# A change to a kernel

A Trainium2 kernel in raw Bass. Each change is traced through the code before it is run; then its result is given, and at the end why.

## The inputs

From the reference program:

~~~python
kernel_name = 'mk_gnn_resnorm_d1_gnn_r8_697fc6'
~~~

The reference program's inputs, by name, type and shape:

~~~text
x: float32 [6250, 256]
src: int32 [100000]
dst: int32 [100000]
L0_gnn_Wq: float32 [256, 256]
L0_gnn_bq: float32 [256]
L0_gnn_Wk: float32 [256, 256]
L0_gnn_bk: float32 [256]
L0_gnn_Wv: float32 [256, 256]
L0_gnn_bv: float32 [256]
L0_gnn_Wp: float32 [256, 256]
L0_gnn_bp: float32 [256]
L0_gnn_ln_g: float32 [256]
L0_gnn_ln_b: float32 [256]
L0_gnn_W1: float32 [1024, 256]
L0_gnn_b1: float32 [1024]
L0_gnn_W2: float32 [256, 1024]
L0_gnn_b2: float32 [256]
~~~

## The kernel

This version passes the check below. Parts that the changes do not touch are left out, as marked.

~~~python
import concourse.bass as bass
from concourse import mybir
from contextlib import ExitStack
P = 128
C, H = 256, 8
HD = C // H
HIDDEN = 4 * C
KC = C // P
FC = HIDDEN // P
ACC = C + H
TILES = 4
SLOTS = 8
HALF_TURN = SLOTS // 2
# ... lines 14 to 19 stand in the diff
CLIP = 10.0
SCALE = float(HD) ** -0.5
EPS = 1e-5
ROOT_SHARE = float(C) ** -0.5
ROOT_STEPS = 3 + 3 + 5 + 1
NORM_STEPS = 2 + ROOT_STEPS
ROOT_MAGIC = float(0x5F3759DF)
NO_NODE = 1 << 20
SB = 2 * P
# ... lines 29 to 34 left out
X_TILE = TILES - 1
# ... lines 36 to 39 left out
IOTA_COL = 2 * TILES * H
GENERAL_STEPS = 15 + FC + 2 * NORM_STEPS
def configure(nodes, edges):
    global NODES, EDGES, BATCHES, PAIRS, TURNS, HALVES, EDGE_COLS, FULL_TILES, REST
    global UNITS, ROWS, SUPERBLOCKS, FIRST_ROWS, WINDOWS, CHECKED, Q_UNITS, Q_CHECKED, LAST_TILES
    global KV_HALVES, LOOPED, LOOP_FROM, X_TURN, X_TILES, X_EARLY
    NODES, EDGES = nodes, edges
    HALVES = -(-edges // (P * HALF))
    BATCHES = HALVES * HALF // TILES
    PAIRS = BATCHES // 2
    TURNS = -(-(BATCHES + 3) // SLOTS)
# ... lines 51 to 55 left out
    X_TILES += [divmod(2 * p + 5, SLOTS) + (X_TILE,) for p in range(X_ODD)]
    X_TILES += [(turn, X_SLOT, X_TILE) for turn in range(TURNS) if x_turn(turn)]
    EDGE_COLS = BATCHES * TILES
    FULL_TILES, REST = divmod(edges, P)
    UNITS = max(-(-(nodes + STORE_ROWS) // SB), EARLY_Q)
    Q_UNITS = EARLY_Q + TURNS - 1
    Q_CHECKED = (PAIRS - 2) // 4
    ROWS = UNITS * SB
    KV_HALVES = sum(kv_halves(u) for u in range(UNITS))
    SUPERBLOCKS = -(-nodes // SB)
# ... lines 66 to 76 left out
def x_tiles(turn, i):
    if not isinstance(turn, int):
        return (X_TILE,) if i == X_SLOT else ()
    return tuple(t for u, b, t in X_TILES if (u, b) == (turn, i))
# ... lines 81 to 84 left out
def kv_done(turn, i):
    if isinstance(turn, int):
        return sum(16 * (TILES - len(x_tiles(u, i))) for u in range(turn + 1))
    each = 16 * (TILES - len(x_tiles(turn, i)))
    return turn * each + (kv_done(LOOP_FROM, i) - LOOP_FROM * each)
configure(6250, 100000)
def gnn_program(nc, xT, x, x_src, w_qkvT, b_kv, wpT, b_rows, ln_gb, w1T, b1, w2T, edge_src, edge_dst, edge_dstT,
                bases, out):
    f32, f32r, i32 = mybir.dt.float32, mybir.dt.float32r, mybir.dt.int32
# ... lines 94 to 96 left out
    agg_dram = nc.dram_tensor("agg_rows", [ROWS, ACC], f32).ap()
    ctx, early = ExitStack(), ExitStack()
    with ctx:
        def sb(name, shape, dt=f32, stack=ctx):
            return stack.enter_context(nc.sbuf_tensor(name, shape, dt))
        def sem(name):
            return ctx.enter_context(nc.semaphore(name))
        iota_row = sb("iota_row", [P, P])
# ... lines 105 to 122 left out
        general_flag = sb("general_flag", [1, 1], i32)
        bases_sb = sb("bases_sb", [P, PAIRS + 1], i32)
# ... lines 125 to 128 left out
        least = sb("least", [1, 4])
        slack = sb("slack", [1, PAIRS + CHECKED + Q_CHECKED])
        xg = sb("xg", [P, max(len(X_TILES) - X_EARLY, 1), C])
        xgT = sb("xgT", [P, KC, P])
        x_src_sb = sb("x_src_sb", [P, len(X_TILES)], i32)
        src_sb = sb("src_sb", [P, 4, HALF], i32)
# ... lines 135 to 140 stand in the diff
        acc_sb = sb("acc_sb", [P, 4, ACC])
        agg_in = sb("agg_in", [P, 2, ACC])
        x_in = sb("x_in", [P, 2, C])
        den = sb("den", [P, 2, H])
        rden = sb("rden", [P, 2, H])
        wv = sb("wv", [P, 2, C])
        wvT = sb("wvT", [P, 2 * C])
        x2 = sb("x2", [P, 2, C])
        xx = sb("xx", [P, 2, C])
        hn = sb("hn", [P, 2, C])
        hT = sb("hT", [P, KC, SB])
        hid = sb("hid", [P, FC, SB])
        z = sb("z", [P, 2, C])
        y_out = sb("y_out", [P, 2, C])
        stats = sb("stats", [P, 4, 6])
        mv = sb("mv", [P, 4, 2])
        row_sums = sb("row_sums", [P, 4])
# ... lines 158 to 165 stand in the diff
        beyond = sb("beyond", [P, EDGE_COLS], f32, early)
        parts = sb("parts", [P, 3, PAIR_TILES + 1], f32, early)
        tile_start = sb("tile_start", [P, 2, TILES], f32, early)
        wkv_sb = sb("wkv_sb", [P, 2, KC, 2 * C], f32r, early)
        bkv_sb = sb("bkv_sb", [P, 2 * C], f32, early)
        xT_sb = sb("xT_sb", [P, X_SLOTS, KC, SB], f32, early)
# ... lines 172 to 174 left out
        kv = sb("kv", [P, SLOTS, TILES, 2 * C])
        prod = sb("prod", [P, 2, TILES * C])
        staged = sb("staged", [P, 2, ACC])
        clipped = sb("clipped", [P, 2, TILES * H])
        score = sb("score", [P, 2, TILES * H])
        quad = ctx.enter_context(nc.psum_tensor("quad", [P, 4, 512], f32))
        bank4 = ctx.enter_context(nc.psum_tensor("bank4", [P, 512], f32))
        bank5 = ctx.enter_context(nc.psum_tensor("bank5", [P, 512], f32))
        bank6 = ctx.enter_context(nc.psum_tensor("bank6", [P, 512], f32))
        bank7 = ctx.enter_context(nc.psum_tensor("bank7", [P, 512], f32))
# ... lines 185 to 221 left out
        s_kv = [sem(f"kv_in{t}") for t in range(SLOTS)]
        s_xsrc = sem("x_sources_in")
        s_xe = sem("early_x_rows_in")
        s_xg = sem("x_rows_in")
        s_xrow = sem("x_tile_copied")
        s_xkv = sem("x_kv_ready")
        s_xgT = sem("x_rows_transposed")
        s_xgTc = sem("x_columns_copied")
        s_xkvm = sem("x_rows_projected")
        s_oh = sem("onehots_ready")
        s_ohT = sem("transposed_onehots_ready")
        s_stc = sem("sums_staged")
        s_qe = sem("q_rows_ready")
        s_prod = sem("prod_ready")
        s_score = sem("score_ready")
        s_clip = sem("clipped_ready")
        s_exp = sem("exp_ready")
        s_ev = sem("weighted_ready")
        s_part = sem("tiles_summed")
        s_mrg = sem("pairs_merged")
        s_csel = sem("carry_column_ready")
        s_accc = sem("sums_copied")
        s_aggst = sem("sums_stored")
# ... lines 245 to 277 left out
        g_kv = [sem(f"general_kv_in{i}") for i in range(HALF)]
# ... lines 279 to 294 left out
        s_gate_pool = sem("gate_pool")
# ... lines 296 to 307 left out
        def exists(n, count):
            return 0 <= n < count if isinstance(n, int) else True
# ... lines 310 to 318 left out
        def gathered(n):
            if not isinstance(n, int) or n < SLOTS:
                return TILES
            return sum((n // 2 * PAIR_TILES + 2 * t + n % 2) * P < EDGES for t in range(TILES))
# ... lines 323 to 326 left out
        def general_tiles(eng, window_start=None, group_start=None, tile=None, window_end=None):
            with eng.Fori(0, WINDOWS) as w:
                if window_start:
                    window_start(w)
                with eng.Fori(0, HALVES) as g:
                    if group_start:
                        group_start(w * HALVES + g, g)
                    for i in range(HALF if tile else 0):
                        tile((w * HALVES + g) * HALF + i, w * HALVES + g, i)
# ... lines 336 to 346 left out
        def gather_rows(rows, index):
            return nc.gpsimd.indirect_dma_start(
                out=rows, out_offset=None, in_=kv_dram,
                in_offset=bass.IndirectOffsetOnAxis(ap=index, axis=0))
        def guard_den():
            return nc.vector.tensor_scalar(den[:], agg_in[:, :, C:ACC], 1e-30, None, ALU.max)
# ... lines 353 to 358 left out
        def wv_transposes(bank=bank6):
            for a in range(2):
                for k in range(KC):
                    last = nc.tensor.transpose(bank[:, (a * KC + k) * P:(a * KC + k + 1) * P],
# ... lines 363 to 369 left out
        def out_projection():
            bias_matmul(bank6[:], 0)
            for a in range(2):
                for k in range(KC):
                    last = nc.tensor.matmul(bank6[:, a * C:(a + 1) * C],
# ... lines 375 to 381 left out
        def h_transposes():
            for k in range(KC):
                for a in range(2):
                    last = nc.tensor.transpose(bank7[:, k * SB + a * P:k * SB + (a + 1) * P],
                                               hn[:, a, k * P:(k + 1) * P], ident[:])
            return last
        def scale_hT():
            for k in range(KC):
                last = nc.scalar.activation(hT[:, k], bank7[:, k * SB:(k + 1) * SB], ACT.Identity,
                                            scale=lngb_sb[:, k, 0:1], bias=lngb_sb[:, k, 1:2])
            return last
        def ffn1_pair(pair, bank=bank7):
            for j in range(2):
                f = 2 * pair + j
                for k in range(KC):
                    last = nc.tensor.matmul(bank[:, j * SB:(j + 1) * SB],
# ... lines 398 to 400 left out
        def bias_pair(pair, bank=bank7):
            for j in range(2):
                f = 2 * pair + j
                last = nc.scalar.activation(hid[:, f], bank[:, j * SB:(j + 1) * SB], ACT.Identity,
# ... lines 405 to 408 left out
        def ffn2_part(fs, bank=bank6):
            if fs[0] == 0:
                bias_matmul(bank[:], 2 * C)
            for f in fs:
                for a in range(2):
                    last = nc.tensor.matmul(bank[:, a * C:(a + 1) * C], hid[:, f, a * P:(a + 1) * P],
# ... lines 415 to 419 left out
        def moments(tiles, step):
            rows = [(i, x2[:, i] if i < 2 else z[:, i - 2]) for i in range(tiles.start, tiles.stop)]
            step(*[nc.vector.bn_stats(stats[:, i], v) for i, v in rows])
            nc.vector.sem_inc(s_gate_dve, 1)
            step(*[nc.vector.bn_aggr(mv[:, i], stats[:, i]) for i, v in rows])
        def inverse_roots(tiles, step):
            y, v, half, r, t, shift = (root[:, tiles, c:c + 1] for c in range(6))
            step(nc.vector.tensor_scalar(v, mv[:, tiles, 1:2], EPS, None, ALU.add))
            step(nc.vector.tensor_scalar(half, v, -0.5, None, ALU.mult),
                 nc.vector.tensor_scalar(t.bitcast(i32), v.bitcast(i32), 1, None, ALU.logical_shift_right))
            step(nc.vector.tensor_scalar(y.bitcast(i32), t.bitcast(i32), -1.0, ROOT_MAGIC, ALU.mult, ALU.add))
# ... lines 431 to 438 left out
            step(nc.vector.scalar_tensor_tensor(shift, mv[:, tiles, 0:1], -1.0, y, ALU.mult, ALU.mult))
        def scale_rows(to, rows, first, tiles=range(2)):
            for a in tiles:
                last = nc.scalar.activation(to[:, a], rows[:, a], ACT.Identity, scale=root[:, first + a, 0:1],
                                            bias=root[:, first + a, 5:6])
            return last
        def norm_rows(to, rows, first):
            for a in range(2):
                last = nc.vector.tensor_scalar(to[:, a], rows[:, a], mv[:, first + a, 0:1],
                                               root[:, first + a, 0:1], ALU.subtract, ALU.mult)
            return last
        def node_rows(s, dram, rows):
            if isinstance(s, int) and s == 0:
                return dram[0:FIRST_ROWS, :], rows[0:FIRST_ROWS, 0]
            return dram[bass.ds((s - 1) * SB + FIRST_ROWS, SB), :].rearrange("(a p) n -> p a n", p=P), rows[:]
        def load_sums(s):
            stored, rows = node_rows(s, agg_dram, agg_in)
# ... lines 456 to 464 left out
        def _(sp):
# ... lines 466 to 475 left out
            def load_destination_rows(turn, t):
                cols = bass.ds(turn * (SLOTS * P) + t * (HALF_TURN * P), HALF_TURN * P)
# ... lines 478 to 487 left out
            for h in range(min(4, HALVES)):
                sp.dma_start(src_sb[:, h], edge_src[:, h * HALF:(h + 1) * HALF]).then_inc(s_src[h], 16)
# ... lines 490 to 509 left out
            def pair_base(p):
                sp.sem_inc(s_gate_sp, 1)
                return sp.value_load(bases_sb[0:1, bass.ds(p, 1)], min_val=0, max_val=NODES - 1)
            def load_q_windows(p, slot):
                if exists(p - 4, PAIRS):
                    sp.wait_ge(s_qe, 2 * p - 6)
                base = pair_base(p)
                for i in range(TILES):
                    sp.dma_start(qwin[WIN * i:WIN * (i + 1), slot], q_dram[bass.ds(base + WINDOW_STARTS[i], WIN), :])\
                        .then_inc(s_qwin[slot], 16)
            def load_next_rows(turn, t):
                sp.wait_ge(s_ohT, 4 * turn + 2 * t + 2)
                sp.sem_inc(s_gate_sp, 1)
                load_destination_rows(turn + 1, t)
            def load_sources(turn, parity, t):
                for b in range(4):
                    sp.wait_ge(s_kv[4 * t + b], kv_done(turn, 4 * t + b))
                    sp.sem_inc(s_gate_sp, 1)
                buffer = 2 * parity + t
                sp.dma_start(src_sb[:, buffer], edge_src[:, bass.ds((2 * turn + (4 + t)) * HALF, HALF)])\
                    .then_inc(s_src[buffer], 16)
            def load_q_unit(turn):
                if exists(turn - 1, Q_UNITS - EARLY_Q):
                    sp.wait_ge(f_qm, turn)
                    sp.sem_inc(s_gate_sp, 1)
                sp.dma_start(xq_sb[:], xT[:, bass.ds((turn + EARLY_Q) * SB, SB)].rearrange("(k p) n -> p k n", p=P))\
                    .then_inc(f_xq, 16)
            def store_q_unit(turn):
                sp.wait_ge(f_qb, turn + 1)
                sp.sem_inc(s_gate_sp, 1)
                sp.dma_start(q_dram[bass.ds((turn + EARLY_Q) * SB, SB), :].rearrange("(a p) n -> p a n", p=P), q_next[:])\
                    .then_inc(f_qst, 16)
            def store_sums(p, slot):
                base = pair_base(p)
                sp.wait_ge(s_accc, p + 1)
                if exists(p - 1, PAIRS):
                    sp.sem_inc(s_gate_sp, 1)
                    sp.wait_ge(s_aggst, 16 * p)
                sp.sem_inc(s_gate_sp, 1)
                sp.dma_start(agg_dram[bass.ds(base, STORE_ROWS), :], acc_sb[FIRST_OUT:FIRST_OUT + STORE_ROWS, slot])\
                    .then_inc(s_aggst, 16)
            def load_weights(turn, i):
                if (turn, i) == (0, 5):
                    sp.dma_start(wp_sb[:].rearrange("p (k n) -> p k n", k=KC),
                                 wpT.rearrange("(k p) n -> p k n", p=P)).then_inc(s_wp, 16)
                if (turn, i) in ((0, 7), (1, 1)):
                    k = turn
                    sp.dma_start(w1_sb[:, k * HIDDEN:(k + 1) * HIDDEN], w1T[k * P:(k + 1) * P, :]).then_inc(s_w1, 16)
                if (turn, i) in ((1, 3), (1, 5)):
# ... lines 559 to 562 left out
            def load_node_sums(s):
                sp.wait_ge(s_aggst, 16 * pairs_needed(s))
                if exists(s - 1, SUPERBLOCKS):
                    sp.sem_inc(s_gate_sp, 1)
                    sp.wait_ge(f_wv, s)
                sp.sem_inc(s_gate_sp, 1)
                load_sums(s).then_inc(f_agg, 16)
            def load_node_x(s):
                if exists(s - 1, SUPERBLOCKS):
                    sp.wait_ge(f_xx, s)
                sp.sem_inc(s_gate_sp, 1)
                load_x(s).then_inc(f_x, 16)
            def load_last_x(s):
                sp.wait_ge(f_x, 16 * s)
                sp.wait_ge(f_qst, 16 * (Q_UNITS - EARLY_Q))
                sp.sem_inc(s_gate_sp, 1)
                load_x(s, q_next).then_inc(f_x, 16)
            def store_nodes(s):
                sp.wait_ge(f_out, s + 1)
                if exists(s - 1, SUPERBLOCKS):
                    sp.sem_inc(s_gate_sp, 1)
                    sp.wait_ge(f_st, 16 * s)
                sp.sem_inc(s_gate_sp, 1)
                store_out(s).then_inc(f_st, 16)
            def edges(turn, r, parity):
                for i in range(SLOTS):
                    n = SLOTS * turn + i
                    done = 4 * turn + i // 2 - 2
# ... lines 591 to 594 left out
                    if i % 2 == 1 and exists(done, PAIRS):
                        store_sums(done, (i // 2 + 2) % 4)
# ... lines 597 to 623 left out
            last = SUPERBLOCKS - 1
            load_node_sums(last)
            for s in range(max(TURNS - 4, 0), SUPERBLOCKS - 1):
                store_nodes(s)
            for a in range(2):
                sp.wait_ge(f_out, SUPERBLOCKS + a)
                first = (last - 1) * SB + FIRST_ROWS + a * P
                sp.dma_start(out[first:first + P, :], y_out[:, a]).then_inc(f_st, 16)
            sp.wait_ge(f_st, 16 * (SUPERBLOCKS + 1))
            def general():
                sp.sem_inc(g_turn, 1)
                def window(w):
                    sp.wait_ge(g_turn, w * (HALVES * HALF) + 1)
                    sp.sem_inc(s_gate_sp, 1)
                    sp.dma_start(qwin[:, 0], q_dram[bass.ds(w * P, P), :]).then_inc(g_q, 16)
                def group(n, g):
                    sp.wait_ge(g_turn, n * HALF + 1)
                    sp.sem_inc(s_gate_sp, 1)
                    sp.dma_start(src_sb[:, 0], edge_src[:, bass.ds(g * HALF, HALF)]).then_inc(g_src, 16)
                    sp.dma_start(g_dst_sb[:], edge_dst[:, bass.ds(g * HALF, HALF)]).then_inc(g_dst, 16)
                def store(w):
                    sp.wait_ge(g_turn, (w + 1) * (HALVES * HALF) + 1)
                    sp.sem_inc(s_gate_sp, 1)
                    sp.dma_start(agg_dram[bass.ds(w * P, P), :], acc_sb[:, 0]).then_inc(g_st, 16)
                    sp.wait_ge(g_st, 16 * (w + 1))
                    sp.sem_inc(s_gate_sp, 1)
                general_tiles(sp, window_start=window, group_start=group, window_end=store)
                def nodes(s):
                    if exists(s - 1, SUPERBLOCKS):
                        sp.wait_ge(g_out, 16 * s)
                        sp.sem_inc(s_gate_sp, 1)
# ... lines 655 to 657 left out
                    sp.sem_inc(s_gate_sp, 1)
# ... lines 659 to 663 left out
        def _(pool):
# ... lines 665 to 667 left out
            nc.gpsimd.iota(iota_row[:], [[1, P]], base=0, channel_multiplier=0,
                           allow_small_or_imprecise_dtypes=True).then_inc(s_const, 1)
            nc.gpsimd.iota(iota_col[:], [[0, 1]], base=0, channel_multiplier=1,
                           allow_small_or_imprecise_dtypes=True).then_inc(s_const, 1)
            nc.gpsimd.memset(one_col[:], 1.0).then_inc(s_const, 1)
            nc.gpsimd.iota(node_ends[:], [[SB, CHECKED]], base=FIRST_ROWS, channel_multiplier=0,
                           allow_small_or_imprecise_dtypes=True).then_inc(s_const, 1)
            nc.gpsimd.iota(q_ends[:], [[SB, Q_CHECKED]], base=EARLY_Q * SB - STORE_ROWS, channel_multiplier=0,
                           allow_small_or_imprecise_dtypes=True).then_inc(s_const, 1)
            pool.wait_ge(s_const, 7)
            for i in range(TILES):
                if i:
                    pool.wait_ge(s_placer, i)
                nc.gpsimd.iota(place_row[WIN * i:WIN * (i + 1), :], [[0, 1]], base=WINDOW_STARTS[i],
                               channel_multiplier=1, allow_small_or_imprecise_dtypes=True).then_inc(s_placer, 1)
            nc.gpsimd.memset(one_rows[:].bitcast(f32), 1.0).then_inc(s_const, 1)
            pool.wait_ge(s_ident, 1)
            pool.wait_ge(s_placer, TILES)
            nc.gpsimd.affine_select(out=ident[:], in_=ident[:], compare_op=ALU.not_equal, fill=1.0,
                                    base=0, pattern=[[-1, P]], channel_multiplier=1).then_inc(s_const, 1)
            pool.wait_ge(s_xsrc, 16)
            for k in range(len(X_TILES)):
                pool.wait_ge(s_mm, min(4 + 14 * k // 9, KV_HALVES))
                nc.gpsimd.indirect_dma_start(
                    out=x_rows(k), out_offset=None, in_=x,
                    in_offset=bass.IndirectOffsetOnAxis(ap=x_src_sb[:, k:k + 1], axis=0))\
                    .then_inc(s_xe if k < X_EARLY else s_xg, 16)
            pool.wait_ge(s_chk, 8)
# ... lines 696 to 701 stand in the diff
                    buffer = 2 * parity + i // 4
                    if not exists(n, BATCHES):
                        continue
# ... lines 705 to 715 stand in the diff
                    pool.wait_ge(g_src, 16 * (n + 1))
                def tile(m, n, i):
                    pool.wait_ge(g_turn, m + 1)
                    pool.sem_inc(s_gate_pool, 1)
                    gather_rows(kv[:, 0, 0, :], src_sb[:, 0, i:i + 1]).then_inc(g_kv[i], 16)
                general_tiles(pool, group_start=group, tile=tile)
            on_general(pool, general)
        @block.tensor
        def _(pe):
            def split_matmul(rows, terms):
                passes = [(l[i], r[j]) for i, j in ((0, 0), (0, 1), (1, 0)) for l, r in terms]
                for n, (lhsT, rhs) in enumerate(passes):
                    last = nc.tensor.matmul(rows, lhsT, rhs, start=(n == 0), stop=(n == len(passes) - 1))
                return last
            def first_rows(rows):
# ... lines 731 to 740 left out
                for k in range(KC):
                    last = nc.tensor.matmul(rows, x_lo[k], w_hi[k], start=False, stop=(k == KC - 1))
                return last
# ... lines 744 to 757 left out
            def early_units():
# ... lines 759 to 762 left out
                for e in range(EARLY_Q):
                    n = KV_HALVES + e
                    pe.wait_ge(s_kvb, n - 3)
                    for a in range(2):
                        rows = quad[:, n % 4, a * C:(a + 1) * C]
                        bias_matmul(rows, 6 * C)
                        for k in range(KC):
                            last = nc.tensor.matmul(rows, early_x[e][:, k, a * P:(a + 1) * P], wqkv_in[:, k, 0:C],
                                                    start=False, stop=(k == KC - 1))
                    last.then_inc(s_qm, 1)
            def merge(p, slot):
                pe.wait_ge(s_stc, p + 1)
                pe.wait_ge(s_csel, p + 1)
                nc.tensor.matmul(bank4[:, 0:ACC], place[:, slot % 2], staged[:, slot % 2], start=True, stop=True)\
                    .then_inc(s_mrg, 1)
            def q_rows(n, slot, p, uses):
                pe.wait_ge(s_qwin[slot // 2], 64 * uses)
                pe.wait_ge(s_ohT, p + 1)
                if exists(n - 1, BATCHES):
                    pe.wait_ge(s_prod, n)
                cols = slice(slot % 2 * P, (slot % 2 + 1) * P)
                for i in range(TILES):
                    rows = slice(WIN * i, WIN * (i + 1))
                    last = nc.tensor.matmul(quad[:, i, 0:C], onehotT[rows, slot // 2, cols], qwin[rows, slot // 2],
                                            start=True, stop=True)
                last.then_inc(s_qe, 1)
            def sums(n, slot, p):
                pe.wait_ge(s_ev, n + 1)
                if slot % 2 == 0 and exists(p - 1, PAIRS):
                    pe.wait_ge(s_accc, p)
                for i in range(TILES):
                    last = nc.tensor.matmul(bank4[WIN * i:WIN * (i + 1), 0:ACC],
                                            onehot[:, slot // 2, TILES * (slot % 2) + i, :], ev[:, slot % 4, i],
                                            start=(slot % 2 == 0 and (i > 0 or not exists(p - 1, PAIRS))),
                                            stop=(slot % 2 == 1), skip_group_check=(i == 0))
                last.then_inc(s_part, 1)
            def project_q(turn):
# ... lines 800 to 802 left out
                for a in range(2):
                    bias_matmul(bank6[:, a * C:(a + 1) * C], 6 * C)
                    for k in range(KC):
                        last = nc.tensor.matmul(bank6[:, a * C:(a + 1) * C], xq_sb[:, k, a * P:(a + 1) * P],
                                                wqkv_in[:, k, 0:C], start=False, stop=(k == KC - 1))
                last.then_inc(f_qm, 1)
            def transpose_x(k, rows, bank=bank7, col=0):
                for j in range(KC):
                    last = nc.tensor.transpose(bank[:, col + j * P:col + (j + 1) * P], rows[:, j * P:(j + 1) * P], ident[:])
                last.then_inc(s_xgT, 1)
            def project_x(k, columns, bank=bank7):
                pe.wait_ge(s_xgTc, k + 1)
                bias_matmul(bank[:], 4 * C)
                for j in range(KC):
                    last = nc.tensor.matmul(bank[:], columns[:, j], wqkv_in[:, j, C:3 * C], start=False,
                                            stop=(j == KC - 1))
                last.then_inc(s_xkvm, 1)
            def first_x_tiles():
# ... lines 821 to 823 left out
                transpose_x(2, x_rows(2), bank4, 0)
                project_x(0, hT[:, :, 0:P])
                pe.wait_ge(s_xgTc, X_FIRST)
                project_x(1, hT[:, :, P:SB], bank4)
# ... lines 828 to 855 left out
            def ffn2(s, part):
# ... lines 857 to 864 left out
                last = ffn2_part(F2_PARTS[part])
                if part == 2:
                    last.then_inc(f_f2, 1)
# ... lines 868 to 923 left out
            pe.wait_ge(s_prod, BATCHES)
            ffn2_part(range(FC), quad[:, 1]).then_inc(f_f2, 1)
            pe.wait_ge(f_wv, s + 1)
            pe.wait_ge(s_accc, PAIRS)
            wv_transposes(bank4).then_inc(f_wvT, 1)
# ... lines 929 to 937 left out
            ffn2_part(range(FC // 2), bank4)
            pe.wait_ge(f_tail, FC)
            ffn2_part(range(FC // 2, FC), bank4).then_inc(f_f2, 1)
# ... lines 941 to 944 left out
            pe.wait_ge(s_ev, BATCHES)
            pe.wait_ge(f_x2, s + 1)
            for a, bank in enumerate((bank5, bank6)):
                rows = bank[:, 0:C]
                bias_matmul(rows, 2 * C)
                for f in range(FC):
                    if a == 0:
                        pe.wait_ge(f_tail, FC + f + 1)
                    done = nc.tensor.matmul(rows, hid[:, f, a * P:(a + 1) * P], w2_sb[:, f * C:(f + 1) * C],
                                            start=False, stop=(f == FC - 1))
                done.then_inc(f_f2, 1)
            def general():
                def tile(m, n, i):
                    pe.wait_ge(g_oh, m + 1)
                    nc.tensor.transpose(bank4[:, 0:P], distance[:, 0:P], ident[:]).then_inc(g_ohT, 1)
# ... lines 960 to 963 left out
                    nc.tensor.matmul(bank5[:, 0:ACC], distance[:, 0:P], ev[:, 0, 0], start=True, stop=True)\
                        .then_inc(g_acc, 1)
                def window(w):
                    pe.wait_ge(g_q, 16 * (w + 1))
                    pe.sem_inc(s_gate_pe, 1)
                general_tiles(pe, window_start=window, tile=tile)
                def nodes(s):
                    done = GENERAL_STEPS * s
                    pe.wait_ge(g_node, done + 3)
                    wv_transposes().then_inc(g_node, 1)
                    pe.wait_ge(g_node, done + 5)
                    out_projection().then_inc(g_node, 1)
                    done = done + 8 + NORM_STEPS + 1
                    pe.wait_ge(g_node, done)
                    h_transposes().then_inc(g_node, 1)
                    for pair in range(FC // 2):
                        pe.wait_ge(g_node, done + 2 + 2 * pair)
                        ffn1_pair(pair).then_inc(g_node, 1)
                    pe.wait_ge(g_node, done + 3 + FC)
# ... lines 983 to 986 left out
        def _(act):
            def x_high(u):
# ... lines 989 to 991 left out
                nc.scalar.activation(xT_parts[:, u % 2, 0], xT_sb[:, u % X_SLOTS], ACT.Copy).then_inc(s_xhi, 1)
            def weight_high(t):
                act.wait_ge(s_w[t], 16)
                nc.scalar.activation(wkv_sb[:, 0, t], wqkv_in[:, t, C:3 * C], ACT.Copy).then_inc(s_whi, 1)
# ... lines 996 to 999 left out
            for u in range(1, UNITS):
                x_high(u)
                for e in range(EARLY_Q):
                    if u == min(e + 2, UNITS - 1):
                        nc.scalar.activation(early_x[e], xT_sb[:, e], ACT.Copy).then_inc(s_xq, 1)
                if u == min(BIAS_SPLIT[0], UNITS - 1):
                    act.wait_ge(s_rows, 16 * 3)
                    nc.scalar.activation(bias_rows[0:1], bias_in[:], ACT.Copy).then_inc(s_bias, 1)
            def transposed_onehots(p, slot, uses):
# ... lines 1009 to 1011 left out
                nc.scalar.activation(distance[:], dst_rows[:, slot // 2, slot % 2 * 2 * P:(slot % 2 + 1) * 2 * P],
                                     ACT.Abs, bias=minus_start[:, bass.ds(p, 1)]).then_inc(s_dist, 1)
# ... lines 1014 to 1017 left out
            def exponent(n, slot):
                act.wait_ge(s_clip, n + 1)
                if exists(n - 1, BATCHES):
                    act.wait_ge(s_ev, n)
                if exists(n - 4, BATCHES):
                    act.wait_ge(s_part, n - 3)
                first = EX_COL + slot % 2 * TILES * H
                nc.scalar.activation(bank5[:, first:first + TILES * H], clipped[:, slot % 2], ACT.Exp, scale=SCALE)
                nc.scalar.activation(ev[:, slot % 4, :, C:ACC],
                                     clipped[:, slot % 2].rearrange("p (i h) -> p i h", h=H),
                                     ACT.Exp, scale=SCALE).then_inc(s_exp, 1)
            def stage(p, slot):
                act.wait_ge(s_part, 2 * p + 2)
                if exists(p - 2, PAIRS):
                    act.wait_ge(s_mrg, p - 1)
                nc.scalar.activation(staged[:, slot % 2], bank4[:, 0:ACC], ACT.Copy).then_inc(s_stc, 1)
            def copy_sums(p, slot):
                act.wait_ge(s_mrg, p + 1)
                if exists(p - 4, PAIRS):
                    act.wait_ge(s_aggst, 16 * (p - 3))
                nc.scalar.activation(acc_sb[:, slot], bank4[:, 0:ACC], ACT.Copy).then_inc(s_accc, 1)
            def select_carry(p, slot):
                nc.scalar.activation(place[:, slot % 2, 0:1], carry_all[:, bass.ds(p, 1)], ACT.Copy).then_inc(s_csel, 1)
            def copy_q(turn):
                act.wait_ge(f_qm, turn + 1)
                if exists(turn - 1, Q_UNITS - EARLY_Q):
                    act.wait_ge(f_qst, 16 * turn)
                nc.scalar.activation(q_next[:].rearrange("p a c -> p (a c)"), bank6[:], ACT.Copy).then_inc(f_qb, 1)
            def copy_x_rows(turn):
                k = x_index(turn, X_SLOT)
# ... lines 1048 to 1050 left out
                nc.scalar.activation(distance[:], xg[:, bass.ds(k - X_EARLY, 1), :].rearrange("p k n -> p (k n)"),
                                     ACT.Copy).then_inc(s_xrow, 1)
            def copy_x_columns(k):
                act.wait_ge(s_xgT, k + 1)
                act.wait_ge(s_xkvm, k)
                nc.scalar.activation(xgT[:].rearrange("p k n -> p (k n)"), bank7[:, 0:KC * P], ACT.Copy)\
                    .then_inc(s_xgTc, 1)
            def copy_x_kv(k, batch, tile, bank=bank7):
                turn, i = batch
                act.wait_ge(s_xkvm, k + 1)
                if exists(turn - 1, TURNS):
                    act.wait_ge(s_ev, SLOTS * (turn - 1) + i + 1)
                nc.scalar.activation(kv[:, i, tile, :], bank[:], ACT.Copy).then_inc(s_xkv, 1)
            def first_x_tiles():
                act.wait_ge(s_xgT, 2)
                nc.scalar.activation(hT[:].rearrange("p k (a n) -> p a k n", n=P),
                                     bank7[:].rearrange("p (a k n) -> p a k n", k=KC, n=P), ACT.Copy).then_inc(s_xgTc, 2)
                act.wait_ge(s_xgT, 3)
                nc.scalar.activation(xgT[:].rearrange("p k n -> p (k n)"), bank4[:, 0:KC * P], ACT.Copy)\
# ... lines 1070 to 1074 left out
                for k, (turn, i, tile) in enumerate(X_TILES[0:X_FIRST]):
                    copy_x_kv(k, (turn, i), tile, (bank7, bank4, bank7)[k])
            def row_moments(rows, first, steps):
                tiles = slice(first, first + 2)
                for a in range(2):
                    done = nc.scalar.activation(hn[:, a], rows[:, a], ACT.Copy,
                                                accum_out=row_sums[:, first + a:first + a + 1])
                done.then_inc(f_sum, 1)
                act.wait_ge(f_sum, steps + 1)
                nc.scalar.activation(mv[:, tiles, 0], row_sums[:, tiles], ACT.Copy, scale=1.0 / C)
                nc.scalar.activation(minus_mean[:, tiles], row_sums[:, tiles], ACT.Copy, scale=-ROOT_SHARE / C)\
                    .then_inc(f_sum, 1)
                act.wait_ge(f_sum, steps + 2)
                for a in range(2):
                    done = nc.scalar.activation(hn[:, a], rows[:, a], ACT.Square, scale=ROOT_SHARE,
                                                bias=minus_mean[:, first + a:first + a + 1],
                                                accum_out=mv[:, first + a, 1:2])
                done.then_inc(f_mom, 1)
# ... lines 1093 to 1123 left out
            def gelu(s, fs=range(FC)):
                act.wait_ge(f_ev, 4 * s + 4)
                done = gelu_hidden(fs)
                if fs.stop == FC:
                    done.then_inc(f_gelu, 1)
# ... lines 1129 to 1163 left out
            def edges(turn, r, parity):
                for i in range(SLOTS):
                    n = SLOTS * turn + i
                    if exists(n - 1, BATCHES):
                        exponent(n - 1, (i - 1) % SLOTS)
                    done = 4 * turn + i // 2 - 2
# ... lines 1170 to 1190 left out
            nc.scalar.activation(bank5[:, IOTA_COL:IOTA_COL + WIN], iota_row[:, 0:WIN], ACT.Copy).then_inc(s_iota, 1)
# ... lines 1192 to 1201 left out
            copy_wvT(bank4).then_inc(f_wvTc, 1)
# ... lines 1203 to 1213 left out
            def general():
                def tile(m, n, i):
                    act.wait_ge(g_ohT, m + 1)
                    nc.scalar.activation(onehotT[:, 0, 0:P], bank4[:, 0:P], ACT.Copy).then_inc(g_ohTc, 1)
# ... lines 1218 to 1221 left out
                def nodes(s):
                    done = GENERAL_STEPS * s
                    act.wait_ge(g_node, done + 4)
                    copy_wvT().then_inc(g_node, 1)
                    done = done + 8 + NORM_STEPS + 1
                    act.wait_ge(g_node, done + 1)
                    scale_hT().then_inc(g_node, 1)
                    for pair in range(FC // 2):
                        act.wait_ge(g_node, done + 3 + 2 * pair)
                        bias_pair(pair).then_inc(g_node, 1)
                    act.wait_ge(g_node, done + 2 + FC)
# ... lines 1233 to 1236 left out
        def _(dve):
# ... lines 1238 to 1255 left out
            def static_places(b):
                nc.vector.memset(place[:, b, 0:FIRST_OUT], 0.0)
                nc.vector.tensor_scalar(place[:, b, FIRST_OUT:P], iota_row[:, 0:P - FIRST_OUT], place_row[:], None,
                                        ALU.is_equal).then_inc(s_place, 1)
            def least_of_full_pairs(kind, values, op):
                nc.vector.tensor_reduce(parts[:, kind, PAIR_TILES:PAIR_TILES + 1], values[:, 0:last_pair], AX.X, op)
            def copy_last_pair(kind, values):
                for odd in range(2):
                    full = (LAST_TILES + 1 - odd) // 2
                    cols = slice(TILES * odd, TILES * odd + full)
                    if full:
                        done = nc.vector.tensor_copy(parts[:, kind, cols],
                                                     values[:, last_pair + cols.start:last_pair + cols.stop])
                if REST and LAST_TILES < PAIR_TILES:
                    c = TILES * (LAST_TILES % 2) + LAST_TILES // 2
                    done = nc.vector.tensor_copy(parts[0:REST, kind, c:c + 1],
                                                 values[0:REST, last_pair + c:last_pair + c + 1])
                return done
            def check_step(k):
# ... lines 1275 to 1279 left out
                if k == 1:
                    dve.wait_ge(s_dloc, 1)
                    dve.wait_ge(s_placer, TILES)
                    for i in range(TILES):
                        nc.vector.memset(tile_start[:, :, i], float(WINDOW_STARTS[i])).then_inc(s_tstart, 1)
                    dve.wait_ge(s_tstart, TILES)
# ... lines 1286 to 1293 left out
                if k == 3:
                    dve.wait_ge(s_rise, 1)
                    nc.vector.tensor_scalar(carry_all[:], base_rise[:], place_row[:], None, ALU.is_equal)\
# ... lines 1297 to 1314 left out
                if k == 11:
                    dve.wait_ge(s_chk, 2)
                    for kind, values, op in kinds:
                        done = nc.vector.tensor_reduce(margins[:, (0, 2, 1)[kind]:(0, 2, 1)[kind] + 1], parts[:, kind],
                                                       AX.X, op)
                    done.then_inc(s_chk, 3)
# ... lines 1321 to 1329 left out
            def set_flag():
                dve.wait_ge(s_chkT, 1)
                dve.wait_ge(s_rise, 1)
                nc.vector.tensor_scalar(slack[:, 0:PAIRS], base_rise[0:1], -1.0, float(STORE_ROWS - 1), ALU.mult, ALU.add)
# ... lines 1334 to 1366 left out
            def onehots(p, slot):
                if exists(p - 1, PAIRS):
                    dve.wait_ge(s_exp, 2 * p - 1)
                if exists(p - 4, PAIRS):
                    dve.wait_ge(s_part, 2 * p - 6)
                nc.vector.tensor_tensor(onehot[:, slot],
                                        dloc[:, bass.ds(p * PAIR_TILES, PAIR_TILES)].unsqueeze(2)
                                        .broadcast_to([P, PAIR_TILES, WIN]),
                                        bank5[:, IOTA_COL:IOTA_COL + WIN].unsqueeze(1)
                                        .broadcast_to([P, PAIR_TILES, WIN]),
                                        ALU.is_equal).then_inc(s_oh, 1)
            def products(n, slot, turn):
                dve.wait_ge(s_kv[slot], kv_done(turn, slot) - 16 * (TILES - gathered(n)))
                if x_tiles(turn, slot):
                    dve.wait_ge(s_xkv, x_index(turn, slot) + 1)
                dve.wait_ge(s_qe, n + 1)
                if exists(n - 2, BATCHES):
                    dve.wait_ge(s_score, n - 1)
                nc.vector.tensor_tensor(prod[:, slot % 2].rearrange("p (i c) -> p i c", c=C), kv[:, slot, :, 0:C],
                                        quad[:, :, 0:C], ALU.mult).then_inc(s_prod, 1)
            def scores(n, slot):
                dve.wait_ge(s_prod, n + 1)
                if exists(n - 2, BATCHES):
# ... lines 1390 to 1392 left out
            def clip(n, slot):
                dve.wait_ge(s_score, n + 1)
                if exists(n - 2, BATCHES):
# ... lines 1396 to 1398 left out
            def weight(n, slot):
                dve.wait_ge(s_exp, n + 1)
                first = EX_COL + slot % 2 * TILES * H
                nc.vector.tensor_tensor(ev[:, slot % 4, :, 0:C].rearrange("p i (h d) -> p i h d", d=HD),
                                        kv[:, slot, :, C:2 * C].rearrange("p i (h d) -> p i h d", d=HD),
                                        bank5[:, first:first + TILES * H].rearrange("p (i h) -> p i h", h=H)
                                        .unsqueeze(3).broadcast_to([P, TILES, H, HD]),
                                        ALU.mult).then_inc(s_ev, 1)
# ... lines 1407 to 1476 left out
            def edges(turn, r, parity):
                for i in range(SLOTS):
                    n = SLOTS * turn + i
                    if exists(n - 1, BATCHES):
                        clip(n - 1, (i - 1) % SLOTS)
                    if exists(n, BATCHES):
# ... lines 1483 to 1485 left out
                    if exists(n - 2, BATCHES):
                        weight(n - 2, (i - 2) % SLOTS)
                    node_steps(turn, i)
                    if exists(n, BATCHES):
# ... lines 1490 to 1502 left out
            output(s - 1, bank4)
# ... lines 1504 to 1508 left out
            for a, bank in enumerate((bank5, bank6)):
                tiles = slice(2 + a, 3 + a)
# ... lines 1511 to 1515 left out
            def general():
                dve.wait_ge(g_turn, 1)
                nc.vector.memset(window_base[:], -float(P)).then_inc(g_win, 1)
                def window(w):
                    if_first = w * 2
                    dve.wait_ge(g_win, if_first + 1)
                    dve.wait_ge(g_turn, w * (HALVES * HALF) + 1)
                    nc.vector.memset(acc_sb[:, 0], 0.0).then_inc(g_win, 1)
# ... lines 1524 to 1527 left out
                    dve.sem_inc(s_gate_dve, 1)
# ... lines 1529 to 1533 left out
                def tile(m, n, i):
                    nc.vector.tensor_tensor(distance[:, 0:P], g_dloc[:, i:i + 1].broadcast_to([P, P]), iota_row[:],
                                            ALU.is_equal).then_inc(g_oh, 1)
# ... lines 1537 to 1555 left out
                    dve.sem_inc(s_gate_dve, 1)
                def stored(w):
                    dve.wait_ge(g_st, 16 * (w + 1))
                    dve.sem_inc(s_gate_dve, 1)
                general_tiles(dve, window_start=window, group_start=group, tile=tile, window_end=stored)
                def nodes(s):
# ... lines 1562 to 1583 left out
                    dve.sem_inc(s_gate_dve, 1)
                general_nodes(dve, nodes)
            on_general(dve, general)
def kernel(**inputs):
# ... lines 1588 to 1593 left out
    fill = EDGE_COLS * P - EDGES
# ... lines 1595 to 1628 left out
~~~

## The check

Each version is built for the chip and then run in the instruction-level simulator with its race detector on. The run must end, and the outputs must be finite and agree with the reference within bounds. A version can fail by a data race, a semaphore race, a deadlock, NaN or inf, wrong values, a read of memory that it has not written, or a refusal by the build. The simulator fills memory that was never written with NaN and refuses most reads of bytes that still belong to an earlier tile. The race detector takes semaphore waits and drains, with what follows from them, as order. Queue order serves between TensorE's matmuls and transposes, except in the row-tile case below; on another engine it does not order a compute instruction's write after an earlier compute instruction's read, whatever the distance. It also counts as data races, when nothing orders them, two engines on one PSUM bank and 32-partition quadrant, reads included; two matmuls from different row tiles of one tiling mode into one bank and quadrant; and two Pool instructions in which different Q7 cores both read or both write the same 16 partitions, the cores being counted from each operand's start partition. A wait on an engine's compute instruction covers its earlier compute instructions. Most reads of SBUF or PSUM bytes last written under another tensor's name are refused, padding included.

## Change 1, to the kernel above

~~~diff
--- before.py
+++ after.py
@@ -14,6 +14,7 @@
 HALF = 16
 WIN = 32
 WINDOW_STARTS = (0, 10, 25, 41)
+PAUSE = 112
 PAIR_TILES = 2 * TILES
 STORE_ROWS = 80
 FIRST_OUT = WIN
@@ -135,6 +136,7 @@
         dst_rows = sb("dst_rows", [P, 2, HALF_TURN * P], i32)
         distance = sb("distance", [P, 2 * P])
         onehotT = sb("onehotT", [P, 4, 2 * P])
+        idle_rows = sb("idle_rows", [P, PAUSE])
         onehot = sb("onehot", [P, 4, PAIR_TILES, WIN])
         qwin = sb("qwin", [P, 4, C])
         ev = sb("ev", [P, 4, TILES, ACC])
@@ -158,8 +160,8 @@
         minus_mean = sb("minus_mean", [P, 4])
         root = sb("root", [P, 4, 6])
         window_base = sb("window_base", [P, 1])
-        g_dst_sb = sb("g_dst_sb", [P, HALF], i32)
-        g_dloc = sb("g_dloc", [P, HALF])
+        g_dst_sb = idle_rows[:, 0:HALF].bitcast(i32)
+        g_dloc = idle_rows[:, HALF:2 * HALF]
         bias_in = sb("bias_in", [1, 7 * C], f32, early)
         bias_lo = sb("bias_lo", [1, 7 * C], f32r, early)
         dst_sb = sb("dst_sb", [P, EDGE_COLS], i32, early)
@@ -696,6 +698,9 @@
             pool.wait_ge(s_lo, 16)
             for t in range(min(ST_SLOTS, UNITS)):
                 pool.wait_ge(s_kvst[t], 16 * (-(-(UNITS - t) // ST_SLOTS)))
+            def pause():
+                nc.gpsimd.affine_select(out=idle_rows[:], in_=iota_row[:, 0:PAUSE], compare_op=ALU.not_equal, fill=1.0,
+                                        base=0, pattern=[[-1, PAUSE]], channel_multiplier=1)
             def edges(turn, r, parity):
                 for i in range(SLOTS):
                     n = SLOTS * turn + i
@@ -705,11 +710,12 @@
                     if i % 4 == 0:
                         pool.wait_ge(s_src[buffer], 16 * (r + 1))
                     if exists(n - SLOTS, BATCHES):
-                        pool.wait_ge(s_ev, n - SLOTS + 1)
-                    pool.sem_inc(s_gate_pool, 1)
+                        pool.wait_ge(s_part, n - SLOTS + 1)
+                        pool.sem_inc(s_gate_pool, 1)
                     for t in range(gathered(n) - len(x_tiles(turn, i))):
                         col = (i % 4) * TILES + t
                         gather_rows(kv[:, i, t, :], src_sb[:, buffer, col:col + 1]).then_inc(s_kv[i], 16)
+                        pause()
             turns(pool, edges)
             def general():
                 def group(n, g):
~~~

### Trace

1. The diff, in order.
 - `PAUSE = 112` is a new constant.
 - `idle_rows` is a new SBUF tensor `[P, 112]` f32, 448 bytes a partition, on the lasting stack `ctx`.
 - `g_dst_sb` and `g_dloc` stop being tensors. They become columns 0:16 (viewed as i32) and 16:32 of `idle_rows`.
 - `pause()` is a Pool `affine_select` from `iota_row[:, 0:112]` into all of `idle_rows`.
 - In Pool's `edges`, the wait for reuse of a `kv` slot moves from `s_ev` to `s_part`, with the same value `n - SLOTS + 1`.
 - `pool.sem_inc(s_gate_pool, 1)` moves under `if exists(n - SLOTS, BATCHES)`.
 - `pause()` follows every `gather_rows` in Pool's `edges`.

2. Space. The growth is 448 bytes, less two tensors of 16 * 4 = 64 bytes each: 320 bytes a partition. Many declarations are left out, so the total cannot be formed. `idle_rows` is declared on `ctx` ahead of the `early` tensors, so the early tensors and the later `kv`, `prod`, `staged`, `clipped`, `score` stay in the same order relative to each other. A small unknown remains.

3. Is the operand form of `pause` legal? Output and input are both SBUF, f32, `[128, 112]`, both from partition 0. The pattern `[[-1, 112]]` covers 112 elements, and the start is element-aligned. `ident` is built by the same instruction with `[[-1, P]]` over P columns. No PSUM operand appears, which the Trainium skill's GPSIMD page would forbid. The form closes.

4. Who writes `iota_row` before `pause` reads it? The first Pool `iota` writes `iota_row[:]` with `.then_inc(s_const, 1)`, and `pool.wait_ge(s_const, 7)` comes long before `edges`. Five of the seven increments are printed here; the others lie in left-out lines. Whatever their source, core k of a read from partition 0 takes only partitions 16k to 16k+15, which the same core wrote. No printed line writes `iota_row` again. Columns 0:112 lie inside its 128. This is no unwritten read.

5. Can two pauses race with each other? Batch 0 issues gather t=0, pause, gather t=1, pause, and so on, each writing `idle_rows`. Every pause starts at partition 0, so each core writes only its own 16 partitions, and the different-cores case of the check does not arise. The Trainium skill's GPSIMD page says a core starts instruction N+1 when it has finished its share of N, so one core's writes to its partitions follow each other. A write after an earlier read, which queue order would not cover, needs a reader of `idle_rows`. The main path has none: its only readers are the general path's two views. The input `iota_row` is never the output. Inside the main path this closes.

6. Does `s_part` still protect `kv`? Slot i is refilled for batch n after batch n-8 was used. `weight` reads `kv[:, slot, :, C:2 * C]` and increments `s_ev`. `products` reads the other half earlier, and `weight` reaches its turn through `s_exp`, `s_clip`, `s_score` and `s_prod`. `sums(n, slot, p)` begins `pe.wait_ge(s_ev, n + 1)` and its last matmul does `last.then_inc(s_part, 1)`.
 - n=8: wait `s_part >= 1`, met by sums of batch 0, which waited for `s_ev >= 1`.
 - n=100: wait `s_part >= 93`, batch 92, after `s_ev >= 93`.
 - HALVES = ceil(100000 / 2048) = 49, so BATCHES = 49 * 16 / 4 = 196. The last batch, n=195, waits for 188, sums of batch 187.
 The new wait is later than the old one and implies it. The printed increments of `s_part` are one per batch from one engine, so no other increment can meet the wait.

7. Does the later wait close a cycle? Gather n needs sums(n-8). For an even batch, pair p = (n-8)/2, sums wait `s_accc >= p`, that is `copy_sums(p-1)`. This needs `merge(p-1)`, hence `stage(p-1)`, hence `s_part >= 2p`, batches up to n-9. `copy_sums(p-1)` also waits `s_aggst >= 16 * (p-4)`, the store of pair p-5. SP calls `store_sums(done, ...)` at odd i with `done = 4 * turn + i // 2 - 2`; pair p-5 is reached at loop index 2(p-5)+5 = n-13. For n=100: p=46, pair 41, index 87.
 Where `load_sources` sits in SP's loop is left out, but its printed wait names batches of its own turn. `onehots` and `exponent` already wait on `s_part`: `act.wait_ge(s_part, n - 3)` in `exponent(n)` needs sums(n-4). So the existing pipeline already demands sums within four batches, while Pool may run eight ahead. None of the printed links needs gather n or a later one. The x rows are all gathered before `edges`, so the x projections do not wait on it either. No cycle is seen.

8. Does dropping the gate in turn 0 lose an order? For n=0 to 7 the waits are `s_src` at i=0 and i=4, and before them `s_chk`, `s_lo` and the `s_kvst` series. They stand on Pool's own queue ahead of the gathers. A wait followed directly by an indirect DMA already stands in the x loop: `pool.wait_ge(s_mm, ...)`, then `indirect_dma_start`. From turn 1 on, `exists(n - SLOTS, BATCHES)` holds for every batch not skipped, and for a register-held n `exists` returns True, so the gate remains. No printed line waits on `s_gate_pool`, so eight fewer increments starve nobody in sight.

9. Do pauses disturb the index buffers? `gather_rows` increments `s_kv[i]` on DMA completion, not on the pause. `load_sources` waits for `kv_done` before overwriting `src_sb`. `products` waits for the same counts. `x_tiles` subtracts from the gathers and from `kv_done` alike, so the counts are unchanged.

10. Are the views usable in the general path? `idle_rows[:, 0:HALF].bitcast(i32)` is a 4-byte to 4-byte view, and `g_dst_sb[:]` as a DMA destination is `[128, 16]` i32. `g_dloc[:, i:i + 1].broadcast_to([P, P])` slices a `[128, 16]` view. The bytes now belong to one name, `idle_rows`, so the other-name refusal does not arise between them.

11. Is the first general write ordered after the last pause? SP's `sp.dma_start(g_dst_sb[:], ...)` waits `g_turn >= 1`, which SP raises itself. SP first waits `f_st` for the final stores, and that chain covers every gather and the pauses before it. The pause after the very last gather increments nothing, so the printed lines do not order it before that DMA. This is a real exposure if the general branch runs; the body of `on_general` is left out. The branch is guarded by the flag built from the checks and serves inputs that do not fit the windows. With the drawn inputs that the main path is configured for, it should not run, and code not run leaves no accesses to race.

12. Weighing. No fault was found on the main path. The candidates, in order, are the unsignalled last pause against `g_dst_sb` (only if the general path executes) and the unknown 320 bytes. The riskiest access on the main path is the gather into a reused `kv` slot, closed by `pe.wait_ge(s_ev, n + 1)` ahead of `last.then_inc(s_part, 1)`. The pauses only delay Pool and write bytes that nothing reads there. The forecast is a pass.

Verdict before the run: it passes the check (chance of passing: 80 in 100).

### Result

The version failed with a data race.

~~~text
RaceCondition: Single-core race (core 0)
WRITE(idle_rows) without proper synchronization with prior op WRITE(idle_rows) which is Pool instruction #53, but this WRITE is only synchronized with Pool instructions through #19.
Prior Instruction I-3038 :  PL TensorScalarAffineSelect out=[dt.float32@idle_rows_set:[[112, 128], [1, 112]]] in=[R[Pool_val_1065353216_3039], dt.float32@iota_row_set:[[128, 128], [1, 112]]] base=0 pattern=[[-1, 112]] channel_multiplier=1 compare_op=AluOpType.not_equal fill_value=nan 
Current Instruction I-3044 :  PL TensorScalarAffineSelect out=[dt.float32@idle_rows_set:[[112, 128], [1, 112]]] in=[R[Pool_val_1065353216_3045], dt.float32@iota_row_set:[[128, 128], [1, 112]]] base=0 pattern=[[-1, 112]] channel_multiplier=1 compare_op=AluOpType.not_equal fill_value=nan 
~~~

## Trying a fix

The message sets one Pool write of `idle_rows`, I-3044, against an earlier one, I-3038. The prior write is Pool instruction #53, and the current one is synchronized with Pool only through #19. Both are the `affine_select` of `pause()`, which follows each `gather_rows` in Pool's `edges`. It carries no `then_inc` and nothing waits for the pause before it, so queue order alone stands between two writes of the same bytes. The call `pause()` in the gather loop set it off. A repair has to count each pause and have the next wait for the running total. `s_placer` can carry the count: Pool has waited for its `TILES` increments before any pause, so later increments cannot meet the printed waits for them early. The last pause has the same gap towards `g_dst_sb`, so SP must wait for the total before raising `g_turn`.

~~~diff
--- before.py
+++ after.py
@@ -319,4 +319,13 @@
             for turn in range(LOOP_FROM + 2 * LOOPED, TURNS):
                 body(turn, turn // 2, turn % 2)
+        def gathers_of(turn, i):
+            n = SLOTS * turn + i
+            return gathered(n) - len(x_tiles(turn, i)) if exists(n, BATCHES) else 0
+        def paused_before(turn, i):
+            here = sum(gathers_of(turn, j) for j in range(i))
+            if isinstance(turn, int):
+                return here + sum(gathers_of(u, j) for u in range(turn) for j in range(SLOTS))
+            each = sum(gathers_of(turn, j) for j in range(SLOTS))
+            return turn * each + (paused_before(LOOP_FROM, 0) - LOOP_FROM * each + here)
         def gathered(n):
             if not isinstance(n, int) or n < SLOTS:
@@ -634,4 +643,5 @@
             sp.wait_ge(f_st, 16 * (SUPERBLOCKS + 1))
             def general():
+                sp.wait_ge(s_placer, TILES + paused_before(TURNS, 0))
                 sp.sem_inc(g_turn, 1)
                 def window(w):
@@ -699,7 +709,10 @@
             for t in range(min(ST_SLOTS, UNITS)):
                 pool.wait_ge(s_kvst[t], 16 * (-(-(UNITS - t) // ST_SLOTS)))
-            def pause():
+            def pause(before):
+                pool.wait_ge(s_placer, TILES + before)
+                if not isinstance(before, int):
+                    pool.sem_inc(s_gate_pool, 1)
                 nc.gpsimd.affine_select(out=idle_rows[:], in_=iota_row[:, 0:PAUSE], compare_op=ALU.not_equal, fill=1.0,
-                                        base=0, pattern=[[-1, PAUSE]], channel_multiplier=1)
+                                        base=0, pattern=[[-1, PAUSE]], channel_multiplier=1).then_inc(s_placer, 1)
             def edges(turn, r, parity):
                 for i in range(SLOTS):
@@ -716,5 +729,5 @@
                         col = (i % 4) * TILES + t
                         gather_rows(kv[:, i, t, :], src_sb[:, buffer, col:col + 1]).then_inc(s_kv[i], 16)
-                        pause()
+                        pause(t + paused_before(turn, i))
             turns(pool, edges)
             def general():
~~~

Each pause waits for the four `place_row` writes and for exactly the pauses issued before it, so every earlier write of `idle_rows` is complete. The total follows the gather loop's own bound, so batch 195 counts the three gathers of batch 194. No semaphore is added. The remaining risks are a left-out user of `s_placer`, the register-held wait values in Pool's loop, and whatever the first race hid. A pass is more likely than not. Chance of passing: 76 in 100.

The patched version passed the check.

The run confirms that with each pause counted on `s_placer` and awaited, the race on `idle_rows` is gone; the patched version was not run on a chip. It cures the fault that the check reports and adds no semaphore. Counting each pause is one repair and not the only one, as "has to" would have it: the check also takes a drain as order. It gives up some run-ahead: a gather now queues behind the wait for the pause two before it. SP's new wait before `g_turn`, the other place mended, was not tested alone, and the run does not show that the general path executed.

## Why change 1 failed

The rule that decides comes from the check: semaphore waits and drains, with what follows from them, make order, and queue order is said to serve between TensorE instructions, except across row tiles. The message shows that it did not order these two Pool writes. A write after a write on Pool therefore needs a wait or a drain between them, and a wait needs an increment to wait for. Before the change Pool's `edges` held only gathers, each counted by `s_kv`, and `g_dst_sb` and `g_dloc` had bytes of their own.

A chip would likely not be harmed by this pair (not run). Both operands start at partition 0, so each core rewrites its own partitions. The Trainium skill's GPSIMD page says a core starts the next instruction after finishing its share. The values are identical, and nothing on the main path reads them.

The trace in hindsight. Step 5 went wrong. It asked the right question, "Can two pauses race with each other?", and closed it with "one core's writes to its partitions follow each other", adding only that a write after an earlier read "needs a reader of `idle_rows`". It took the GPSIMD page's account of a core as the detector's idea of order, though the check's text and the missing increment were both printed. Step 12 carries the error on where it says "No fault was found on the main path".

Step 11 saw that the last pause increments nothing, but it is unsupported where it says the `f_st` chain "covers every gather and the pauses before it". A gather's `s_kv` is raised by its DMA, and nothing printed makes it cover an earlier pause. The patched version closes this with SP's wait for the full count. Whether that exposure was ever met rests on the general path, which no run singled out.

Step 6's account of `s_part` holds, and the patched version keeps that wait.

To carry over. When instructions on Pool write the same bytes repeatedly, look for a wait or a drain between successive writes: under this check, same cores, equal values and the lack of a reader do not replace it.
